# Prologue reschedule in phase 1: GpSimd root forming and the similarity inverse, and VectorE row statistics and the normalized similarity matrix

A Trainium2 kernel in raw Bass, reviewed for correctness before it was run.

## The reference

~~~python
import numpy as np
import jax
import jax.numpy as jnp
def _softmax(x, axis=-1):
    return jax.nn.softmax(x, axis=axis)
def _gelu(x):
    return jax.nn.gelu(x, approximate=True)
def _silu(x):
    return jax.nn.silu(x)
def _sigmoid(x):
    return jax.nn.sigmoid(x)
def _layernorm(x, axis=-1, eps=1e-05):
    m = jnp.mean(x, axis=axis, keepdims=True)
    v = jnp.var(x, axis=axis, keepdims=True)
    return (x - m) / jnp.sqrt(v + eps)
def _scatter_add(tgt, idx, src, axis=0):
    return tgt.at[idx].add(src)
def _segment_sum(src, seg, n):
    return jax.ops.segment_sum(src, seg, n)
kernel_name = 'mk_lm_tower_d1_tok_ids1024_r4_c5c45f'
def setup_inputs(seed: int=0):
    np.random.seed(seed)
    _w = jnp.asarray
    def _rec_inputs():
        import jax
        import jax.numpy as jnp
        _rk = jax.random.key(seed)
        x = jax.random.randint(jax.random.fold_in(_rk, 1), (64, 128), 0, 12500, jnp.int32)
        return x
    x = _rec_inputs()
    def _L0_tok_setup():
        import jax, jax.numpy as jnp
        import numpy as np
        VOCAB = 12500
        EMBED_DIM = 256
        HALF = EMBED_DIM // 2
        BATCH, SEQ = (32, 512)
        key = jax.random.key(seed)
        ks = jax.random.split(key, 7)
        token_ids = jax.random.randint(ks[0], (BATCH, SEQ), 0, VOCAB)
        token_table = jax.random.normal(ks[1], (VOCAB, HALF), dtype=jnp.float32)
        op_table = jax.random.normal(ks[2], (10, HALF), dtype=jnp.float32)
        var_table = jax.random.normal(ks[3], (10, HALF), dtype=jnp.float32)
        const_table = jax.random.normal(ks[4], (10, HALF), dtype=jnp.float32)
        struct_table = jax.random.normal(ks[5], (10, HALF), dtype=jnp.float32)
        special_table = jax.random.normal(ks[6], (VOCAB - 40, HALF), dtype=jnp.float32)
        return {'token_ids': token_ids, 'token_table': token_table, 'op_table': op_table, 'var_table': var_table, 'const_table': const_table, 'struct_table': struct_table, 'special_table': special_table}
    _L0_tok_all = _L0_tok_setup()
    _L0_tok_in = {k: v for k, v in _L0_tok_all.items() if k in ('token_table', 'op_table', 'var_table', 'const_table', 'struct_table', 'special_table')}
    del _L0_tok_all
    def _L0_attn_setup():
        import jax, jax.numpy as jnp
        import numpy as np
        B, S, E, H = (4, 1024, 256, 16)
        D = E // H
        def _phi(x):
            return jax.nn.elu(x) + 1.0
        key = jax.random.key(seed)
        k1, k2, k3 = jax.random.split(key, 3)
        x = jax.random.normal(k1, (B, S, E), dtype=jnp.float32)
        W_qkv = jax.random.normal(k2, (E, 3 * E), dtype=jnp.float32) * E ** (-0.5)
        b_qkv = jnp.zeros((3 * E,), dtype=jnp.float32)
        W_proj = jax.random.normal(k3, (E, E), dtype=jnp.float32) * E ** (-0.5)
        b_proj = jnp.zeros((E,), dtype=jnp.float32)
        return {'x': x, 'W_qkv': W_qkv, 'b_qkv': b_qkv, 'W_proj': W_proj, 'b_proj': b_proj}
    _L0_attn_all = _L0_attn_setup()
    _L0_attn_in = {k: v for k, v in _L0_attn_all.items() if k in ('W_qkv', 'b_qkv', 'W_proj', 'b_proj')}
    del _L0_attn_all
    def _L0_ffn_setup():
        import jax, jax.numpy as jnp
        import numpy as np
        import math
        HID, HD, E, MIN_E = (256, 128, 16, 2)
        B, T = (4, 512)
        IS_CAUSAL = True
        def _l2norm(x, axis):
            return x / jnp.sqrt(jnp.sum(x * x, axis=axis, keepdims=True) + 1e-12)
        def _gating(hidden_states, sim_matrix, gates):
            b, t, c = hidden_states.shape
            flat = hidden_states.reshape(b * t, c)
            logits = _l2norm(flat, -1) @ _l2norm(sim_matrix, 0) - jax.nn.sigmoid(gates)
            gated = jax.nn.relu(logits)
            mask = (gated > 0).astype(gated.dtype)
            inactive = jnp.sum(mask, axis=1) == 0
            _, top_idx = jax.lax.top_k(logits, MIN_E)
            fb = jnp.sum(jax.nn.one_hot(top_idx, E, dtype=mask.dtype), axis=1)
            mask = mask + inactive[:, None].astype(mask.dtype) * fb
            masked = jnp.where(mask > 0, gated, -jnp.inf)
            probs = jax.nn.softmax(masked, axis=-1)
            return probs
        key = jax.random.key(seed)
        ks = jax.random.split(key, 6)
        a_qkv = math.sqrt(6.0 / (HID + HD))
        a_o = math.sqrt(6.0 / (HD + HID))
        return {'hidden_states': jax.random.normal(ks[0], (B, T, HID), jnp.float32), 'sim_matrix': jax.random.normal(ks[1], (HID, E), jnp.float32), 'gates': jnp.zeros((E,), jnp.float32), 'q_proj': jax.random.uniform(ks[2], (E, HID, HD), jnp.float32, -a_qkv, a_qkv), 'k_proj': jax.random.uniform(ks[3], (E, HID, HD), jnp.float32, -a_qkv, a_qkv), 'v_proj': jax.random.uniform(ks[4], (E, HID, HD), jnp.float32, -a_qkv, a_qkv), 'o_proj': jax.random.uniform(ks[5], (E, HD, HID), jnp.float32, -a_o, a_o)}
    _L0_ffn_all = _L0_ffn_setup()
    _L0_ffn_in = {k: v for k, v in _L0_ffn_all.items() if k in ('sim_matrix', 'gates', 'q_proj', 'k_proj', 'v_proj', 'o_proj')}
    del _L0_ffn_all
    return {'x': x, 'L0_tok_token_table': _L0_tok_in['token_table'], 'L0_tok_op_table': _L0_tok_in['op_table'], 'L0_tok_var_table': _L0_tok_in['var_table'], 'L0_tok_const_table': _L0_tok_in['const_table'], 'L0_tok_struct_table': _L0_tok_in['struct_table'], 'L0_tok_special_table': _L0_tok_in['special_table'], 'L0_attn_W_qkv': _L0_attn_in['W_qkv'], 'L0_attn_b_qkv': _L0_attn_in['b_qkv'], 'L0_attn_W_proj': _L0_attn_in['W_proj'], 'L0_attn_b_proj': _L0_attn_in['b_proj'], 'L0_ffn_sim_matrix': _L0_ffn_in['sim_matrix'], 'L0_ffn_gates': _L0_ffn_in['gates'], 'L0_ffn_q_proj': _L0_ffn_in['q_proj'], 'L0_ffn_k_proj': _L0_ffn_in['k_proj'], 'L0_ffn_v_proj': _L0_ffn_in['v_proj'], 'L0_ffn_o_proj': _L0_ffn_in['o_proj']}
def reference(x, L0_tok_token_table, L0_tok_op_table, L0_tok_var_table, L0_tok_const_table, L0_tok_struct_table, L0_tok_special_table, L0_attn_W_qkv, L0_attn_b_qkv, L0_attn_W_proj, L0_attn_b_proj, L0_ffn_sim_matrix, L0_ffn_gates, L0_ffn_q_proj, L0_ffn_k_proj, L0_ffn_v_proj, L0_ffn_o_proj):
    import jax
    import jax.numpy as jnp
    def _L0_tok_ref(token_ids, token_table, op_table, var_table, const_table, struct_table, special_table):
        import jax, jax.numpy as jnp
        import numpy as np
        VOCAB = 12500
        EMBED_DIM = 256
        HALF = EMBED_DIM // 2
        BATCH, SEQ = (32, 512)
        token_embeds = token_table[token_ids]
        cat_table = jnp.concatenate([op_table, var_table, const_table, struct_table, special_table], axis=0)
        category_embeds = cat_table[token_ids]
        return jnp.concatenate([token_embeds, category_embeds], axis=-1)
    def _L0_attn_ref(x, W_qkv, b_qkv, W_proj, b_proj):
        import jax, jax.numpy as jnp
        import numpy as np
        B, S, E, H = (4, 1024, 256, 16)
        D = E // H
        def _phi(x):
            return jax.nn.elu(x) + 1.0
        b, s, _ = x.shape
        qkv = (x @ W_qkv + b_qkv).reshape(b, s, 3, H, D)
        q, k, v = (qkv[:, :, 0], qkv[:, :, 1], qkv[:, :, 2])
        pq, pk = (_phi(q), _phi(k))
        kv = jnp.einsum('bshd,bshm->bhmd', pk, v)
        z = 1.0 / (jnp.einsum('bshd,bhd->bsh', pq, pk.sum(axis=1)) + 1e-06)
        attn = jnp.einsum('bshd,bhmd,bsh->bshm', pq, kv, z)
        attn = attn.reshape(b, s, H * D)
        _proj = attn @ W_proj + b_proj
        return attn
    def _L0_ffn_ref(hidden_states, sim_matrix, gates, q_proj, k_proj, v_proj, o_proj):
        import jax, jax.numpy as jnp
        import numpy as np
        import math
        HID, HD, E, MIN_E = (256, 128, 16, 2)
        B, T = (4, 512)
        IS_CAUSAL = True
        def _l2norm(x, axis):
            return x / jnp.sqrt(jnp.sum(x * x, axis=axis, keepdims=True) + 1e-12)
        def _gating(hidden_states, sim_matrix, gates):
            b, t, c = hidden_states.shape
            flat = hidden_states.reshape(b * t, c)
            logits = _l2norm(flat, -1) @ _l2norm(sim_matrix, 0) - jax.nn.sigmoid(gates)
            gated = jax.nn.relu(logits)
            mask = (gated > 0).astype(gated.dtype)
            inactive = jnp.sum(mask, axis=1) == 0
            _, top_idx = jax.lax.top_k(logits, MIN_E)
            fb = jnp.sum(jax.nn.one_hot(top_idx, E, dtype=mask.dtype), axis=1)
            mask = mask + inactive[:, None].astype(mask.dtype) * fb
            masked = jnp.where(mask > 0, gated, -jnp.inf)
            probs = jax.nn.softmax(masked, axis=-1)
            return probs
        b, t, c = hidden_states.shape
        rw = _gating(hidden_states, sim_matrix, gates).reshape(b, t, E)
        q = jnp.einsum('btc,ech,bte->bth', hidden_states, q_proj, rw)
        k = jnp.einsum('btc,ech,bte->bth', hidden_states, k_proj, rw)
        v = jnp.einsum('btc,ech,bte->bth', hidden_states, v_proj, rw)
        scale = 1.0 / math.sqrt(HD)
        scores = jnp.einsum('bqh,bkh->bqk', q, k) * scale
        if IS_CAUSAL:
            causal = jnp.tril(jnp.ones((t, t), dtype=bool))
            scores = jnp.where(causal[None], scores, -jnp.inf)
        attn = jax.nn.softmax(scores, axis=-1)
        ao = jnp.einsum('bqk,bkh->bqh', attn, v)
        out = jnp.einsum('bth,ehc,bte->btc', ao, o_proj, rw)
        return out
    h = _L0_tok_ref(x, L0_tok_token_table, L0_tok_op_table, L0_tok_var_table, L0_tok_const_table, L0_tok_struct_table, L0_tok_special_table)
    h = h + _L0_attn_ref(_layernorm(h, axis=-1), L0_attn_W_qkv, L0_attn_b_qkv, L0_attn_W_proj, L0_attn_b_proj)
    h = h + _L0_ffn_ref(_layernorm(h, axis=-1), L0_ffn_sim_matrix, L0_ffn_gates, L0_ffn_q_proj, L0_ffn_k_proj, L0_ffn_v_proj, L0_ffn_o_proj)
    return h
_drawn_inputs = setup_inputs
def setup_inputs(seed=0):
    import zlib
    import numpy as np
    out = dict(_drawn_inputs(seed))
    spreads = {'L0_attn_b_qkv': (0.0, 0.1), 'L0_attn_b_proj': (0.0, 0.1), 'L0_ffn_gates': (0.0, 0.1)}
    factors = {'L0_tok_op_table': 3.738,
     'L0_tok_var_table': 4.105,
     'L0_tok_const_table': 2.805,
     'L0_tok_struct_table': 3.463}
    for name, (base, spread) in spreads.items():
        noise = np.random.default_rng([zlib.crc32(name.encode()), seed]).standard_normal(out[name].shape)
        drawn = base * np.exp(spread * noise) if base else spread * noise
        out[name] = jnp.asarray(drawn.astype(out[name].dtype))
    for name, factor in factors.items():
        out[name] = (out[name] * factor).astype(out[name].dtype)
    return out
~~~

## The kernel before

This version passed the check below.

Parts that the change does not touch are left out, as marked.

~~~python
from contextlib import ExitStack
import concourse.bass as bass
from concourse import mybir
F32 = mybir.dt.float32
F32R = mybir.dt.float32r
I32 = mybir.dt.int32
U32 = mybir.dt.uint32
ALU = mybir.AluOpType
ACT = mybir.ActivationFunctionType
AX_X = mybir.AxisListType.X
P = 128
LN_EPS = 1e-5
NORM_EPS = 1e-12
DEN_EPS = 1e-6
MASKED = -1.0e30
P1_STEPS = ["ln1_stats", "ln1_moments", "ln2_stats", "ln2_moments", "roots_in", "roots", "centers", "x1_normed", "x1_turned", "x1_T", "x1_lo", "qk_product", "v_product", "qk_negative", "qk_exp", "v_copied",
            "phi", "phi_q_turned", "kv_product", "phi_q_T", "kv_masked", "attn_sums", "attn_den", "attn_z",
            "attn", "h2", "x2_normed", "x2_turned", "x2_T", "logits_product"]
GATE_STEPS = ["gate_scaled", "earlier_rows", "rank_product", "ranks", "position_index"]
P2_STEPS = ["pair_turned", "pair_hi", "pair_lo", "pair_product", "pair_copied"]
DENSE_STEPS = ["dense_stats", "dense_moments", "dense_eps", "dense_root", "dense_x2", "dense_turned", "dense_hi",
               "dense_lo"]
P3_STEPS = ["pair_picked", "first_row", "qkv_sum", "heads_turned", "heads_T", "scores",
            "scores_negmax", "probs", "probs_rsum", "o_weights", "probs_turned", "probs_T", "ao_product",
            "aoT_hi", "aoT_lo", "v_sum", "out_sum"]
class Tile:
    def __init__(self, c, j=None, turns=None):
        self.c, self.j = c, j
# ... lines 29 to 32 left out
        self.turns, self.eighth = turns, None
        if turns is not None or j is None:
            self.eighth = c // 8 if j is None else turns + c // 8
    def shift(self, k):
        return Tile(self.c + k, self.j, self.turns)
    @property
    def exists(self):
        return self.j is not None or self.c >= 0
    def inside(self, n):
        return self.j is not None or 0 <= self.c < n
def run(eng, step, first, last, low, high, turn=4):
    for c in range(first, low):
        step(Tile(c))
    with eng.Fori(0, (high + 1 - low) // turn) as j:
        for k in range(turn):
            step(Tile(low + k, j) if turn == 4 else Tile(low + k, j * 2, j))
    for c in range(high + 1, last + 1):
        step(Tile(c))
def build(nc, x, token_table, op_table, var_table, const_table, struct_table, special_table,
          W_qkv, b_qkv, W_proj, b_proj, sim_matrix, gates, q_proj, k_proj, v_proj, o_proj, out):
    B, T = x.shape
    HALF = token_table.shape[1]
    C = 2 * HALF
    CH = C // P
    E = gates.shape[0]
    HD = q_proj.shape[2]
    Y = 3 * HD
    D = 16
    HG = P // D
    G = C // P
    KVW = P + 2
    NUMW = P + HG
    N_SMALL = sum(t.shape[0] for t in (op_table, var_table, const_table, struct_table))
    N_SPECIAL = special_table.shape[0]
    HALF_SCALE = float(HD) ** -0.25
    REGION = (B + 1) * T
    PAIR_TILES = 2 * B + E
    COPIES, COPY_FROM, COPY_STEPS = 10, -7, 14
    WEIGHTS_FROM, DUMMIES_FROM = 7, 20
    JOINED_FROM = 14
    QUAD = 4
    GROUPS = [(t, QUAD) for t in range(0, B - 8, QUAD)] + [(t, 2) for t in range(B - 8, B, 2)]
    N_ROOTS = B + 3
    N_X2, N_RAW = 10, 4
    LAST_STEP = B + 3
    BIAS_LOW = 32
    OSLOT = E // 2
    POOL_SLOTS = (0, 3, 6)
    DVE_SLOTS = [s for s in range(OSLOT) if s not in POOL_SLOTS]
    assert T == P and HD == P and C == 2 * P and E == 16 and B == 4 * E and PAIR_TILES % 8 == 0
    category = nc.dram_tensor("small_table", [N_SMALL, HALF], F32, kind="Internal").ap()
    embed = nc.dram_tensor("embed_table", [N_SMALL + N_SPECIAL, C], F32, kind="Internal").ap()
    sorted_x = nc.dram_tensor("sorted_x", [E * REGION + E * P, C], F32, kind="Internal").ap()
    sorted_y = nc.dram_tensor("sorted_y", [PAIR_TILES * P, Y], F32, kind="Internal").ap()
    h2_rows = nc.dram_tensor("h2_rows", [B, T, C], F32, kind="Internal").ap()
    with ExitStack() as ctx:
        def sb(name, shape, dt=F32):
            return ctx.enter_context(nc.sbuf_tensor(name, shape, dt))
        def sem(name):
            return ctx.enter_context(nc.semaphore(name))
# ... lines 93 to 127 left out
        h2 = [sb(f"h2_{p}", [P, C]) for p in range(2)]
        stats = sb("stats", [P, 4, 6])
        moments = sb("moments", [P, N_ROOTS, 2, 2])
        roots_in = sb("roots_in", [P, N_ROOTS, 3])
# ... lines 132 to 210 left out
        banks = [ctx.enter_context(nc.psum_tensor(f"bank{b}", [P, 512], F32)) for b in range(8)]
# ... lines 212 to 241 left out
        consts_ready = sem("consts_ready")
        setup_v = sem("setup_v")
        setup_own = sem("setup_own")
        setup_p = sem("setup_p")
# ... lines 246 to 269 left out
        N_CONSTS = 16
# ... lines 271 to 299 left out
        def o_weight_at(i):
            return 3 * E + i.c - 8 if i.j is None and 8 <= i.c < 8 + E else None
        def scatter_done(eng, t):
            if t >= 0:
# ... lines 304 to 310 left out
        def landed_quarter(eng, by_four, tile, dmas=1):
            if tile.exists:
                eng.wait_ge(by_four[tile.q], tile.quarter * (16 * dmas) + 16 * dmas)
        def rows_landed(eng, t):
            n = t // 4 + 1
            eng.wait_ge(rows_gathered[t % 4], 16 * (n + min(n, (JOINED_FROM - t % 4 + 3) // 4)))
# ... lines 317 to 331 left out
        def run1(eng, step):
            for c in range(-7, LAST_STEP + 1):
                step(Tile(c))
        def run2(eng, step):
            for c in range(-8, PAIR_TILES + 1):
                step(Tile(c))
        def run3(eng, step):
            for c in range(-4, B + 1):
                step(Tile(c))
        def fill_regions(eng, half):
            eng.wait_ge(fill_ready, 1)
            n = E // 2
            at = nc.values_load_multi_w_load_instructions(
                fill_i[0:1, half * n:(half + 1) * n], engines=(eng.engine,), min_val=0, max_val=E * REGION - P,
                skip_runtime_bounds_check_because="a region's start and at most B * T counted rows")[1]
            for row in at:
                eng.dma_start(sorted_x[bass.ds(row, P), :], zeros[:, :]).then_inc(regions_filled, 16)
# ... lines 349 to 384 left out
        def _(sp):
# ... lines 386 to 396 left out
            def step1(i):
                at = i.c - COPY_FROM
                if at == 0:
                    landed_quarter(sp, special_gathered, Tile(1))
                if 0 <= at < COPY_STEPS:
                    for part in range(at * 2 * COPIES // COPY_STEPS, (at + 1) * 2 * COPIES // COPY_STEPS):
# ... lines 403 to 432 left out
            def sorted_way():
                rows = {}
                def step2(i):
                    early = i.shift(N_RAW)
                    if i.j is None and o_weight_at(early) is not None:
                        load_weight(sp, o_weight_at(early))
                    tile = i.shift(8)
# ... lines 440 to 449 left out
                    tile = i.shift(-1)
                    if tile.inside(PAIR_TILES) and tile.p:
                        after(sp, "pair_copied", tile)
                        first, buf = tile.shift(-1), y_buf[tile.c % 8 // 4]
# ... lines 454 to 459 left out
            def dense_way():
# ... lines 461 to 468 left out
                def token_tile(t, first):
                    if not first:
                        sp.wait_ge(done["dense_x2"], t)
                    sp.dma_start(row_x[:, 1, :], h2_rows[t]).then_inc(dense_loaded, 16)
# ... lines 473 to 491 left out
        def _(pool):
# ... lines 493 to 531 left out
                               base=D - 1, pattern=[[D, HG]], channel_multiplier=-1).then_inc(consts_ready, 1)
            pool.wait_ge(consts_ready, N_CONSTS)
            pool.wait_ge(setup_v, 2)
            waits_taken = [0]
            def take_wait():
                n = waits_taken[0] % 8
                waits_taken[0] += 1
                pool.tensor_tensor(waiter[:, n:n + 1], ones[:, 0:1], ones[:, 0:1], ALU.add)
            def in_parts(tile):
                return tile.j is None and 0 <= tile.c < JOINED_FROM
            def offsets(index):
                return bass.IndirectOffsetOnAxis(ap=index, axis=0)
            def special_rows(tile):
                if in_parts(tile):
                    pool.indirect_dma_start(out=h[tile.c % 8][:, HALF:C], out_offset=None, in_=special_table,
                                            in_offset=offsets(ids[:, tile.c, 1:2]),
                                            bounds_check=N_SPECIAL - 1, oob_is_err=False
                                            ).then_inc(special_gathered[tile.q], 16)
            def token_rows(tile):
                if in_parts(tile):
                    pool.indirect_dma_start(out=h[tile.c % 8][:, 0:HALF], out_offset=None, in_=token_table,
                                            in_offset=offsets(ids[:, tile.c, 0:1])
                                            ).then_inc(rows_gathered[tile.q], 16)
            def small_rows(tile):
                if in_parts(tile):
                    if tile.c == 0:
                        pool.wait_ge(small_loaded, 64)
                    landed_quarter(pool, special_gathered, tile)
                    pool.indirect_dma_start(out=h[tile.c % 8][:, HALF:C], out_offset=None,
                                            in_=category,
                                            in_offset=offsets(ids[:, tile.c, 0:1]),
                                            bounds_check=N_SMALL - 1, oob_is_err=False
                                            ).then_inc(rows_gathered[tile.q], 16)
            def form_roots(row):
                if 0 <= row < N_ROOTS:
                    pool.wait_ge(done["roots_in"], row + 1)
                    pool.tensor_tensor(roots[:, row, :], roots_in[:, row, :], minus_half[:, 0:3], ALU.pow
                                       ).then_inc(done["roots"], 1)
            def step1(i):
                gather = i.shift(7)
                ramp = i.c in (-5, -4)
                if i.c == -7:
                    special_rows(gather)
                if not ramp and i.c != -3:
                    form_roots(i.c + 4)
                if i.c == -3:
                    pool.tensor_tensor(sim_inv[:, :], sim_norm[:, :], minus_half[:, :], ALU.pow
                                       ).then_inc(setup_p, 1)
                token_rows(gather)
                if ramp:
                    form_roots(i.c + 5)
                small_rows(gather)
                special_rows(gather.shift(1))
                if gather.inside(B) and not in_parts(gather):
                    if gather.c == JOINED_FROM:
                        pool.wait_ge(rows_joined, 16 * (2 * COPIES + 4))
                    pool.indirect_dma_start(out=h[gather.c % 8], out_offset=None, in_=embed,
                                            in_offset=offsets(ids[:, gather.c, 0:1])
                                            ).then_inc(rows_gathered[gather.q], 16)
                for t in scatters_at(i.c):
                    quad_done(pool, "position_index", group_of(t))
                    for n in range(2):
                        if n and len(scatters_at(i.c)) == 1 and i.shift(2).inside(B):
                            after(pool, "h2", i.shift(2))
                        pool.indirect_dma_start(out=sorted_x, out_offset=offsets(position_u[:, t, n:n + 1]),
                                                in_=x2[t % N_X2], in_offset=None
                                                ).then_inc(scattered[t % N_X2], 16)
            run1(pool, step1)
            def sorted_way():
                rows = pair_in_x[:, :, :].rearrange("p b n -> p (b n)")
                term, total = [pqT[:, g, :] for g in range(2)], kvm[:, 0, 0:2 * B]
                count = 0
                for e in range(1, E):
                    if e > 2:
                        pool.wait_ge(pairs_placed, count - 1)
                    pool.tensor_scalar(term[e % 2], rows, float(e * REGION), y_step[:, e:e + 1],
                                       ALU.is_ge, ALU.mult).then_inc(pairs_placed, 1)
                    pool.wait_ge(pairs_placed, count + 1)
                    pool.tensor_tensor(total, rows if e == 1 else total, term[e % 2], ALU.add
                                       ).then_inc(pairs_placed, 1)
                    count += 2
                pool.wait_ge(pairs_placed, count)
                pool.tensor_copy(pair_at[:, :, :].rearrange("p b n -> p (b n)"), total).then_inc(pairs_placed, 1)
                pool.wait_ge(pairs_placed, count + 1)
            def dense_way():
                def token_tile(t, first):
                    pool.wait_ge(done["dense_moments"], t + 1)
                    pool.tensor_tensor(roots_in[:, 0, 0:1], moments[:, 0, 0, 1:2], eps[:, 0:1], ALU.add
                                       ).then_inc(done["dense_eps"], 1)
                    pool.wait_ge(done["dense_eps"], t + 1)
                    pool.tensor_tensor(roots[:, 0, 0:1], roots_in[:, 0, 0:1], minus_half[:, 0:1], ALU.pow
                                       ).then_inc(done["dense_root"], 1)
                every_tile(pool, token_tile)
# ... lines 625 to 663 left out
        def _(act):
# ... lines 665 to 723 left out
            def sorted_way():
                act.wait_ge(weights_v, 3)
                act.activation(gates_open[:, :], gap[:, :], ACT.Exp).then_inc(weights_a, 1)
                def step2(i):
                    tile = i.shift(2)
                    if tile.inside(PAIR_TILES):
                        after(act, "pair_product", tile.shift(-4))
                        after(act, "pair_turned", tile)
                        act.copy(split[tile.q][0][:, :, :].rearrange("p c t -> p (c t)"),
                                 ps_turn[tile.p][:, 0:C]).then_inc(done["pair_hi"], 1)
                    if i.inside(PAIR_TILES) and i.p:
                        y_landed(act, i.shift(-8))
                        after(act, "pair_copied", i.shift(-1))
                        after(act, "pair_product", i)
                        act.copy(y_buf[i.c % 8 // 4][:, i.q, :], ps_y[i.q][:, 0:Y]
                                 ).then_inc(done["pair_copied"], 1)
                    if o_weight_at(i) is not None:
                        weight_hi(act, o_weight_at(i))
                run2(act, step2)
# ... lines 743 to 796 left out
        def _(dve):
            dve.wait_ge(ids_loaded, 16)
            dve.tensor_copy(ids_rows_f[:, :], ids_rows[:, :]).then_inc(setup_v, 1)
            dve.wait_ge(setup_t, 1)
            dve.tensor_copy(ids_f[:, :], ps_x1[:, 0:B]).then_inc(setup_own, 1)
# ... lines 802 to 806 left out
            dve.scalar_tensor_tensor(ids[:, :, 1], ids_f[:, :], float(N_SMALL), ids_low[:, :],
                                     ALU.subtract, ALU.add).then_inc(setup_v, 1)
            dve.wait_ge(inputs_loaded, 64)
            dve.tensor_tensor(sim_sq[:, :, :], sim[:, :, :], sim[:, :, :], ALU.mult).then_inc(setup_v, 1)
            dve.wait_ge(setup_t, 2)
            dve.tensor_scalar(sim_norm[:, :], ps_qk[:, 0:E], NORM_EPS, None, ALU.add).then_inc(setup_v, 1)
            dve.wait_ge(setup_a, 2)
            last_row = slice(BIAS_LOW, BIAS_LOW + 1)
            dve.tensor_tensor(bias[last_row, :], bias_raw[last_row, :], bias[last_row, :].bitcast(F32),
                              ALU.subtract).then_inc(setup_v, 1)
            dve.tensor_scalar(gate_tmp[:, :], gate_bias[:, :], 1.0, None, ALU.add).then_inc(setup_own, 1)
            dve.wait_ge(setup_own, 3)
# ... lines 819 to 827 left out
            def experts_chosen(g):
# ... lines 829 to 831 left out
                ps = ps_logits[g % 2][:, 0:n, :]
                after(dve, "logits_product", Tile(first + n - 1))
                dve.tensor_tensor(energy[:, 0:n], roots[:, rows, 2], roots[:, rows, 1], ALU.mult
                                  ).then_inc(gate_own, gate_count("energy_part"))
# ... lines 836 to 857 left out
                numbers = over_quad(expert_no, n)
                dve.tensor_tensor(is_one[:, 0:n, :], numbers, top_at[:, tiles, 0:1].broadcast_to([P, n, E]),
                                  ALU.is_equal)
                dve.tensor_tensor(is_two[:, 0:n, :], numbers, top_at[:, tiles, 1:2].broadcast_to([P, n, E]),
                                  ALU.is_equal).then_inc(gate_own, gate_count(f"is_two {g}"))
            def rows_counted(g):
                first, n = GROUPS[g]
                quad_done(dve, "rank_product", g - 1)
                before = rows_before(g)
                if g:
                    dve.wait_ge(done["earlier_rows"], before - 1)
                    dve.tensor_copy(before_rows[:, 0, :], before_rows[:, GROUPS[g - 1][1], :].bitcast(F32)
                                    ).then_inc(done["earlier_rows"], 1)
                gate_wait(f"is_two {g}")
                dve.tensor_tensor(top_two[:, 0:n, :], is_one[:, 0:n, :], is_two[:, 0:n, :], ALU.add
                                  ).then_inc(gate_own, gate_count("top_two"))
                gate_wait("top_two")
                for t in range(n):
                    if before + t:
                        dve.wait_ge(done["earlier_rows"], before + t)
                    dve.tensor_tensor(before_rows[:, t + 1, :], before_rows[:, t, :].bitcast(F32),
                                      top_two[:, t, :].bitcast(F32), ALU.add).then_inc(done["earlier_rows"], 1)
            def rows_placed(g):
                first, n = GROUPS[g]
                tiles = slice(first, first + n)
                quad_done(dve, "rank_product", g)
                dve.tensor_tensor(ranks[:, 0:n, :], ps_rank[:, 0:n, :], over_quad(region_start, n), ALU.add
                                  ).then_inc(done["ranks"], 1)
                quad_done(dve, "ranks", g)
                dve.tensor_tensor(picked[:, 0, 0:n, :], ranks[:, 0:n, :], is_one[:, 0:n, :], ALU.mult
                                  ).then_inc(gate_own, gate_count("place_one"))
                dve.tensor_tensor(picked[:, 1, 0:n, :], ranks[:, 0:n, :], is_two[:, 0:n, :], ALU.mult
                                  ).then_inc(gate_own, gate_count("place_two"))
                gate_wait("place_one")
                dve.tensor_reduce(pair_in_x[:, tiles, 0], picked[:, 0, 0:n, :], AX_X, ALU.add)
                gate_wait("place_two")
                dve.tensor_reduce(pair_in_x[:, tiles, 1], picked[:, 1, 0:n, :], AX_X, ALU.add
                                  ).then_inc(gate_own, gate_count("position"))
                gate_wait("position")
                dve.tensor_copy(position_u[:, tiles, :], pair_in_x[:, tiles, :]).then_inc(done["position_index"], 1)
            def step1(i):
                if i.c == -2:
                    dve.wait_ge(setup_p, 1)
                    dve.scalar_tensor_tensor(simn[:, :, :], sim[:, :, :], float(C) ** -0.5,
                                             sim_inv[:, :].unsqueeze(1).broadcast_to([P, CH, E]), ALU.mult, ALU.mult
                                             ).then_inc(setup_v, 1)
                x1_tile, attn_tile, phi_tile, ln1_tile, stats_tile = [i.shift(n) for n in (4, 2, 3, 5, 6)]
                row = i.c + 4
                if 0 <= row < N_ROOTS:
                    dve.wait_ge(done["roots"], row + 1)
                    dve.scalar_tensor_tensor(centers[:, row, :], moments[:, row, :, 0], -1.0, roots[:, row, 0:2],
                                             ALU.mult, ALU.mult).then_inc(done["centers"], 1)
                for n in weights_at(i.c - 1):
                    weight_lo(dve, n)
                if phi_tile.inside(B):
                    after(dve, "kv_product", phi_tile.shift(-1))
                    after(dve, "qk_exp", phi_tile)
                    dve.scalar_tensor_tensor(phi[:, :], ps_qk[:, :], 0.0, qk_e[:, :], ALU.max, ALU.add
                                             ).then_inc(done["phi"], 1)
                if attn_tile.inside(B):
                    after(dve, "attn_sums", attn_tile)
                    dve.tensor_scalar(den[:, :, :], ps_sums[:, :, P:NUMW], DEN_EPS, None, ALU.add
                                      ).then_inc(done["attn_den"], 1)
                if attn_tile.inside(B):
                    after(dve, "attn_den", attn_tile)
                    dve.reciprocal(zden[:, :, :], den[:, :, :]).then_inc(done["attn_z"], 1)
                if attn_tile.inside(B):
                    after(dve, "attn_z", attn_tile)
                    dve.tensor_tensor(attn[:, :].rearrange("p (g h d) -> p g h d", g=G, d=D),
                                      ps_sums[:, :, 0:P].rearrange("p g (h d) -> p g h d", d=D),
                                      zden[:, :, :].unsqueeze(3).broadcast_to([P, G, HG, D]), ALU.mult
                                      ).then_inc(done["attn"], 1)
                if x1_tile.inside(B):
                    after(dve, "x1_T", x1_tile)
                    dve.tensor_tensor(x1T_s[1], ps_x1[:, 0:C], x1T_s[0].bitcast(F32), ALU.subtract
                                      ).then_inc(done["x1_lo"], 1)
                if ln1_tile.inside(B):
                    after(dve, "ln1_stats", ln1_tile)
                    dve.bn_aggr(moments[:, ln1_tile.c, 0, :], stats[:, 2 * i.p, :]).then_inc(done["ln1_moments"], 1)
                if attn_tile.inside(B):
                    landed_half(dve, h2_stored, attn_tile.shift(-2))
                    after(dve, "x2_normed", attn_tile.shift(-2))
                    after(dve, "attn", attn_tile)
                    dve.tensor_tensor(h2[attn_tile.p][:, :], h[attn_tile.c % 8], attn[:, :], ALU.add
                                      ).then_inc(done["h2"], 1)
                if phi_tile.inside(B):
                    after(dve, "attn_sums", phi_tile.shift(-1))
                    after(dve, "kv_product", phi_tile)
                    dve.tensor_tensor(kvm[:, :, 0:P], ps_kv[:, :, 0:P],
                                      head_mask[:, :].unsqueeze(1).broadcast_to([P, G, P]), ALU.mult)
                    dve.tensor_tensor(kvm[:, :, P:NUMW], ps_kv[:, :, P:P + 1].broadcast_to([P, G, HG]),
                                      head_of_row[:, :].unsqueeze(1).broadcast_to([P, G, HG]), ALU.mult
                                      ).then_inc(done["kv_masked"], 1)
                if attn_tile.inside(B):
                    after(dve, "h2", attn_tile)
                    dve.bn_stats(stats[:, 2 * i.p + 1, :], h2[attn_tile.p][:, :]).then_inc(done["ln2_stats"], 1)
                    after(dve, "ln2_stats", attn_tile)
                    dve.bn_aggr(moments[:, attn_tile.c + 3, 1, :], stats[:, 2 * i.p + 1, :]
                                ).then_inc(done["ln2_moments"], 1)
                row = i.c + 5
                if 0 <= row < N_ROOTS:
                    after(dve, "ln1_moments", Tile(min(row, B - 1)))
                    after(dve, "ln2_moments", attn_tile)
                    dve.tensor_scalar(roots_in[:, row, 0:2], moments[:, row, :, 1], LN_EPS, None, ALU.add)
                    dve.tensor_scalar(roots_in[:, row, 2:3], moments[:, row, 1, 1:2], LN_EPS * NORM_EPS / C, None,
                                      ALU.add).then_inc(done["roots_in"], 1)
                for back, piece in ((3, rows_placed), (2, rows_counted), (1, experts_numbered), (0, experts_chosen)):
                    g = group_at(i.c - back)
                    if g is not None:
                        piece(g)
                if i.c == -5:
                    dve.wait_ge(setup_a, 4)
                    dve.tensor_tensor(w_attn_s[1], w_attn[:, :, :], w_attn_s[0].bitcast(F32), ALU.subtract
                                      ).then_inc(setup_v, 1)
                if stats_tile.inside(B):
                    rows_landed(dve, stats_tile.c)
                    dve.bn_stats(stats[:, 2 * (1 - i.p), :], h[stats_tile.c % 8]).then_inc(done["ln1_stats"], 1)
            run1(dve, step1)
            chain = [0]
            def link(ins):
                chain[0] += 1
                ins.then_inc(table_v, 1)
                dve.wait_ge(table_v, chain[0])
            link(dve.tensor_reduce(third_max[:, :], top[:, :, 2], AX_X, ALU.max))
            dve.wait_ge(table_t, 1)
            link(dve.tensor_tensor(next_row[:, :], ps_count, region_start[:, :], ALU.add))
            dve.tensor_copy(fill_i[:, :], next_row[0:1, :]).then_inc(fill_ready, 1)
            link(dve.tensor_scalar(tiles_i[:, :], ps_count, float(P - 1), None, ALU.add))
            link(dve.tensor_scalar(tiles_i[:, :], tiles_i[:, :], P.bit_length() - 1, None,
                                   ALU.arith_shift_right))
            link(dve.tensor_copy(tiles_f[:, :], tiles_i[:, :]))
            link(dve.tensor_tensor_scan(tiles_cum[:, :], ones[:, 0:E], tiles_f[:, :], 0.0, ALU.mult, ALU.add))
            def over_tiles(t):
                return t[:, :].unsqueeze(1).broadcast_to([P, 2, E])
            link(dve.tensor_tensor(full[:, 0, :, :], over_tiles(tiles_cum),
                                   tile_no[:, :].unsqueeze(2).broadcast_to([P, 2, E]), ALU.is_le))
            link(dve.tensor_tensor(full[:, 1, :, :], full[:, 0, :, :], over_tiles(tiles_f), ALU.mult))
            link(dve.tensor_reduce(n_full[:, :, :], full[:, :, :, :], AX_X, ALU.add))
            link(dve.scalar_tensor_tensor(tab_tmp[:, 0:2], n_full[:, 1, :], float(-P), tile_row[:, :],
                                          ALU.mult, ALU.add))
            dve.tensor_scalar(tab[:, :, 0], n_full[:, 0, :], float(E - 1), None, ALU.min)
            link(dve.scalar_tensor_tensor(tab[:, :, 1], n_full[:, 0, :], float(REGION), tab_tmp[:, 0:2],
                                          ALU.mult, ALU.add))
            link(dve.tensor_tensor(before[:, :], tiles_cum[:, :], tiles_f[:, :], ALU.subtract))
            link(dve.scalar_tensor_tensor(y_shift[:, :], before[:, :], float(P), region_start[:, :], ALU.mult,
                                          ALU.subtract))
            link(dve.tensor_tensor(y_step[:, 1:E], y_shift[:, 1:E], y_shift[:, 0:E - 1], ALU.subtract))
            dve.wait_ge(table_t, 2)
            link(dve.tensor_reduce(flag_f[:, :], ps_qk[0:1, 0:P], AX_X, ALU.max))
            link(dve.tensor_scalar(flag_i[:, :], flag_f[:, :], 0.0, None, ALU.is_gt))
            dve.wait_ge(table_t, 3)
            link(dve.tensor_copy(tab_i[0:1, :, :].rearrange("p n t -> p (n t)"), ps_x1[0:1, 0:4 * P]))
            dve.sem_inc(tables_ready, 1)
            def routing_part(n):
                buf = (routing[:, :, :], wide[0])[n // 2 % 2]
                numbers = expert_no[:, :].unsqueeze(1).broadcast_to([P, B, E])
                dve.wait_ge(weights_v, 8 + n)
# ... lines 1015 to 1022 left out
            def sorted_way():
# ... lines 1024 to 1042 left out
                def step2(i):
                    tile = i.shift(2)
                    if tile.inside(PAIR_TILES):
                        after(dve, "pair_hi", tile)
                        hi, lo = [w[:, :, :].rearrange("p c t -> p (c t)") for w in split[tile.q]]
                        dve.tensor_tensor(lo, ps_turn[tile.p][:, 0:C], hi.bitcast(F32), ALU.subtract
                                          ).then_inc(done["pair_lo"], 1)
                    if i.inside(PAIR_TILES) and not i.p:
                        y_landed(dve, i.shift(-8))
                        after(dve, "pair_copied", i.shift(-1))
                        after(dve, "pair_product", i)
                        dve.tensor_copy(y_buf[i.c % 8 // 4][:, i.q, :], ps_y[i.q][:, 0:Y]
                                        ).then_inc(done["pair_copied"], 1)
                    if i.j is None and 0 <= i.c < 5:
                        routing_part(i.c)
                    if o_weight_at(i) is not None:
                        weight_lo(dve, o_weight_at(i))
                run2(dve, step2)
            def dense_way():
# ... lines 1062 to 1089 left out
                def token_tile(t, first):
                    now = routing[:, bass.ds(t, 1), :].rearrange("p o e -> p (o e)")
                    if not first:
                        dve.wait_ge(dense_stored, t * 16)
                    dve.wait_ge(dense_loaded, t * 16 + 16)
                    dve.bn_stats(stats[:, 0, :], row_x[:, 1, :]).then_inc(done["dense_stats"], 1)
                    dve.wait_ge(done["dense_stats"], t + 1)
                    dve.tensor_copy(tab_tmp[:, 0:1], ones[:, 0:1])
                    dve.bn_aggr(moments[:, 0, 0, :], stats[:, 0, :]).then_inc(done["dense_moments"], 1)
                    dve.wait_ge(done["dense_root"], t + 1)
                    dve.tensor_scalar(row_x[:, 0, :], row_x[:, 1, :], moments[:, 0, 0, 0:1], roots[:, 0, 0:1],
# ... lines 1101 to 1120 left out
            def add_slot(tile, s):
# ... lines 1122 to 1126 left out
                for j in range(2):
                    if k:
                        added_done(dve, tile, DVE_SLOTS[k - 1], j)
                    src, weight = ps_o[s % len(ps_o)][:, j * C:(j + 1) * C], rwo[tile.p][:, 2 * s + j:2 * s + j + 1]
                    if k == 0 and j == 1:
                        ins = dve.tensor_scalar(acc[1][:, :], src, weight, None, ALU.mult)
                    else:
# ... lines 1134 to 1186 left out
        def _(pe):
# ... lines 1188 to 1200 left out
            pe.wait_ge(ident_ready, 2)
            pe.wait_ge(setup_v, 1)
            pe.transpose(ps_x1[:, 0:B], ids_rows_f[:, :], ident[0:B, 0:B]).then_inc(setup_t, 1)
            pe.wait_ge(consts_ready, N_CONSTS)
            pe.wait_ge(setup_v, 3)
            for c in range(CH):
                last = pe.matmul(ps_qk[:, 0:E], ones[:, :], sim_sq[:, c, :], start=(c == 0), stop=(c == CH - 1))
            last.then_inc(setup_t, 1)
            pe.wait_ge(attn_loaded, 16)
            pe.wait_ge(setup_a, 3)
            pe.wait_ge(setup_v, 5)
            def attn_product(tile, ps, lo, hi, name):
                pe.matmul(ps[:, 0:hi - lo], ones_r[:, :], bias[:, lo:hi], start=True, stop=False)
# ... lines 1214 to 1219 left out
            def step1(i):
                g = group_at(i.c - 3)
                if g is not None:
                    first, n = GROUPS[g]
                    pe.wait_ge(done["earlier_rows"], rows_before(g + 1) - 1)
                    after(pe, "attn", Tile(min(i.c + 1, B - 1)))
                    pe.matmul(ps_rank[:, 0:n, :], earlier_r[:, :], top_two[:, 0:n, :], start=True, stop=False)
                    pe.matmul(ps_rank[:, 0:n, :], ones_r[:, :], before_rows[:, 0:n, :], start=False, stop=True
# ... lines 1228 to 1237 left out
                if i.inside(B):
# ... lines 1239 to 1243 left out
                    if i.c == 0:
                        pe.wait_ge(setup_v, 7)
                    for c in range(CH):
                        last = pe.matmul(ps_logits[g % 2][:, t, :], halves(x2T)[c], simn[:, c, :],
# ... lines 1248 to 1273 left out
                if tile.inside(B):
                    after(pe, "phi", tile.shift(-1))
                    after(pe, "x1_lo", tile)
                    if tile.c == 0:
                        pe.wait_ge(setup_v, 6)
                    attn_product(tile, ps_qk, 0, 2 * C, "qk_product")
                tile = i.shift(4)
# ... lines 1281 to 1295 left out
            def sorted_way():
                pe.wait_ge(weights_lo, 3 * E)
                experts = {}
                def step2(i):
                    if i.inside(PAIR_TILES) and i.q == 0:
                        loaded = nc.values_load_multi_w_load_instructions(
                            tab_i[0:1, 0, bass.ds(i.t, 4)], engines=(pe.engine,), min_val=0, max_val=E - 1,
# ... lines 1303 to 1317 left out
            def dense_way():
                pe.wait_ge(weights_lo, 3 * E)
                def token_tile(t, first):
                    if not first:
                        pe.wait_ge(dense_added, t * E)
                    pe.wait_ge(done["dense_x2"], t + 1)
# ... lines 1324 to 1380 left out
_INS = ["x", "L0_tok_token_table", "L0_tok_op_table", "L0_tok_var_table", "L0_tok_const_table",
# ... lines 1382 to 1384 left out
def kernel(**inputs):
# ... lines 1386 to 1391 left out
    for name in _INS:
        a = _np.ascontiguousarray(inputs[name])
        arrays[f"in_{name}"] = a
        args.append(nc.dram_tensor(f"in_{name}", a.shape, _mybir.dt.from_np(a.dtype), kind="ExternalInput").ap())
    b, t = inputs["x"].shape
    c = 2 * inputs["L0_tok_token_table"].shape[1]
    args.append(nc.dram_tensor("out_h", (b, t, c), _mybir.dt.float32, kind="ExternalOutput").ap())
# ... lines 1399 to 1402 left out
~~~

## The change

The change reorders the warm-up steps of the phase 1 pipeline so that the first rows reach layer norm sooner. In steps -6 and -5 GpSimd issues the token and small-table gathers of the step before it waits for roots, and the inverse norm of the similarity matrix moves to step -1, with an explicit wait on `setup_v`. VectorE forms `simn` at step 0, just before the first logits need it. It also takes the statistics of row tile 1 in step -4, after the first `centers`, so that waiting for tile 1's gather no longer holds up tile 0.

~~~diff
--- before.py
+++ after.py
@@ -568,21 +568,23 @@
                     pool.tensor_tensor(roots[:, row, :], roots_in[:, row, :], minus_half[:, 0:3], ALU.pow
                                        ).then_inc(done["roots"], 1)
             def step1(i):
                 gather = i.shift(7)
-                ramp = i.c in (-5, -4)
                 if i.c == -7:
                     special_rows(gather)
-                if not ramp and i.c != -3:
+                if i.c in (-3, -2):
+                    form_roots(i.c + 5)
+                elif i.c >= 0:
                     form_roots(i.c + 4)
-                if i.c == -3:
+                token_rows(gather)
+                small_rows(gather)
+                if i.c in (-6, -5):
+                    form_roots(i.c + 6)
+                special_rows(gather.shift(1))
+                if i.c == -1:
+                    pool.wait_ge(setup_v, 4)
                     pool.tensor_tensor(sim_inv[:, :], sim_norm[:, :], minus_half[:, :], ALU.pow
                                        ).then_inc(setup_p, 1)
-                token_rows(gather)
-                if ramp:
-                    form_roots(i.c + 5)
-                small_rows(gather)
-                special_rows(gather.shift(1))
                 if gather.inside(B) and not in_parts(gather):
                     if gather.c == JOINED_FROM:
                         pool.wait_ge(rows_joined, 16 * (2 * COPIES + 4))
                     pool.indirect_dma_start(out=h[gather.c % 8], out_offset=None, in_=embed,
@@ -894,10 +896,13 @@
                 dve.tensor_reduce(pair_in_x[:, tiles, 1], picked[:, 1, 0:n, :], AX_X, ALU.add
                                   ).then_inc(gate_own, gate_count("position"))
                 gate_wait("position")
                 dve.tensor_copy(position_u[:, tiles, :], pair_in_x[:, tiles, :]).then_inc(done["position_index"], 1)
+            def row_stats(tile, slot):
+                rows_landed(dve, tile.c)
+                dve.bn_stats(stats[:, 2 * slot, :], h[tile.c % 8]).then_inc(done["ln1_stats"], 1)
             def step1(i):
-                if i.c == -2:
+                if i.c == 0:
                     dve.wait_ge(setup_p, 1)
                     dve.scalar_tensor_tensor(simn[:, :, :], sim[:, :, :], float(C) ** -0.5,
                                              sim_inv[:, :].unsqueeze(1).broadcast_to([P, CH, E]), ALU.mult, ALU.mult
                                              ).then_inc(setup_v, 1)
@@ -906,8 +911,10 @@
                 if 0 <= row < N_ROOTS:
                     dve.wait_ge(done["roots"], row + 1)
                     dve.scalar_tensor_tensor(centers[:, row, :], moments[:, row, :, 0], -1.0, roots[:, row, 0:2],
                                              ALU.mult, ALU.mult).then_inc(done["centers"], 1)
+                if i.c == -4:
+                    row_stats(Tile(1), 1)
                 for n in weights_at(i.c - 1):
                     weight_lo(dve, n)
                 if phi_tile.inside(B):
                     after(dve, "kv_product", phi_tile.shift(-1))
@@ -968,11 +975,10 @@
                 if i.c == -5:
                     dve.wait_ge(setup_a, 4)
                     dve.tensor_tensor(w_attn_s[1], w_attn[:, :, :], w_attn_s[0].bitcast(F32), ALU.subtract
                                       ).then_inc(setup_v, 1)
-                if stats_tile.inside(B):
-                    rows_landed(dve, stats_tile.c)
-                    dve.bn_stats(stats[:, 2 * (1 - i.p), :], h[stats_tile.c % 8]).then_inc(done["ln1_stats"], 1)
+                if stats_tile.inside(B) and i.c != -5:
+                    row_stats(stats_tile, 1 - i.p)
             run1(dve, step1)
             chain = [0]
             def link(ins):
                 chain[0] += 1
~~~

## The check

The check is the build for the chip, then a run in the instruction-level simulator with its race detector on. The run must end, and the outputs must be finite and agree with the reference within bounds. The ways it can end:

A. it passes
B. a data race: two accesses to the same memory (SBUF, PSUM or DRAM) that nothing orders, a PSUM bank conflict among them
C. a semaphore race: a wait that different increments can meet, or an increment or clear that is not ordered with a wait and can change what the wait sees
D. deadlock or hang: instructions wait on each other for ever, whether the build finds the cycle, the simulator stops, or the run times out
E. NaN or inf turns up in an output or on the way
F. wrong values: finite, but they differ from the reference by more than the check allows
G. a read of memory that was never written or still holds another tile's data, or an access out of bounds
H. the build refuses the kernel: no space, an operand or instruction that the hardware rules do not allow, or a check of the builder such as low-precision accumulation
I. the chip stops the program with an error

## The review, before the run

**Statistics slots, the riskiest place.** `stats` is [P, 4, 6]. Layer norm 1 uses indices 0 and 2, and layer norm 2 uses 1 and 3.

The steady rule is a write to `stats[:, 2 * (1 - i.p), :]` in step i. The read comes one step later through `dve.bn_aggr(moments[:, ln1_tile.c, 0, :], stats[:, 2 * i.p, :])`. The uses of `.p` elsewhere (`y_buf`, `tile.shift(-1)` on odd tiles) fit p = c % 2, and Python gives -5 % 2 = 1 and -4 % 2 = 0.

| Step | p | Before | After |
|---|---|---|---|
| -6 | 0 | tile 0 written to index 2 | same |
| -5 | 1 | tile 0 read from 2; tile 1 written to 0 | tile 0 read from 2; no statistics written |
| -4 | 0 | tile 1 read from 0; tile 2 written to 2 | `row_stats(Tile(1), 1)` writes 2; tile 1 read from 0; tile 2 written to 2 |
| -3 | 1 | tile 2 read from 2; tile 3 written to 0 | same |

Tile 1 is now written and read within step -4, so its slot must be `i.p` = 0. The call passes 1, which is the parity of the tile, whereas the ring places tile c at slot 1 - c % 2.

The aggregate for tile 1 therefore reads `stats[:, 0, :]`. Its first visible writer is tile 3 in step -3. The `ln1_stats` wait is satisfied, because it counts instructions and says nothing about the slot. Tile 1's real statistics sit in index 2 until tile 2 overwrites them unread.

Unless a hidden line clears `stats`, the simulator supplies NaN there. The mean and variance of tile 1 become NaN, followed by `roots_in`, `roots` and `centers` of row 1, then x1 and h2 of that tile. If `stats` were cleared, tile 1 would be normalized with false moments and give finite wrong values.

**Order on `stats`.** The early write to index 2 follows tile 0's aggregate. `after(dve, "ln1_moments", Tile(min(row, B - 1)))` in step -5 already waited for it. The same wait in step -4 separates tile 1's aggregate from later writes. No race is found here.

**Root counts.** `form_roots` now runs row 0 at -6, 1 at -5, 2 at -3, 3 at -2, and c + 4 from step 0. Rows 0 to 66 each occur once and in order, so `row + 1` still matches the `roots` count.

**Warm-up progress.**
- GpSimd waits for `roots_in` 1 at step -6, after issuing tile 1's gathers. VectorE supplies it at step -5 from tile 0 alone.
- Tile 1's rows are issued before that wait, so `rows_landed` at step -4 can be met. That wait is 32 on `rows_gathered[1]`.
- GpSimd's step -5 waits for `roots_in` 2, which VectorE produces at -4 before it needs tile 2. Tile 2 has been issued by then.
- Steps -3 and -2 follow the same pattern.

**Reuse of `h`.** Tile 8's special rows enter `h[0]` at step 0, after `form_roots(4)`. That needs `roots_in` 5, which VectorE forms after `ln2_moments` of tile 1, so h2 of tile 0 is complete. This is unchanged.

**Similarity matrix.** `sim_norm` is the fourth `setup_v` increment, so `pool.wait_ge(setup_v, 4)` is right. `w_attn_s[1]` stays the sixth and `simn` the seventh, matching TensorE's waits for 6 and 7. `setup_p` reaches 1 at GpSimd step -1 and VectorE waits for it at step 0.

A cycle would need VectorE step -1 to depend on TensorE work issued after its `setup_v` 7 wait in step 0. The hidden lines could place `kv_product` there, so a small doubt remains.

**Shapes and space.** No operand shape, dtype, PSUM bank or allocation changes.

The least trust belongs to the literal slot in `row_stats(Tile(1), 1)`. The remaining question is whether the tool reports the unwritten read itself or the NaN it yields. A NaN-filled memory favours the latter.

Chances: A 4%, B 2%, C 1%, D 7%, E 46%, G 30%, F 8%, H 1%, I 1%.

Forecast: E

## The result

The version read memory that it had not written, or went out of bounds.

~~~text
RuntimeError: Attempt to read data for sbuf tensor stats (id: 42) accessed memory that's uninitialized
~~~

## The repair

A later version passed the same check. Against the failing version:

~~~diff
--- before.py
+++ after.py
@@ -907,19 +907,19 @@
                                              sim_inv[:, :].unsqueeze(1).broadcast_to([P, CH, E]), ALU.mult, ALU.mult
                                              ).then_inc(setup_v, 1)
                 x1_tile, attn_tile, phi_tile, ln1_tile, stats_tile = [i.shift(n) for n in (4, 2, 3, 5, 6)]
                 row = i.c + 4
                 if 0 <= row < N_ROOTS:
                     dve.wait_ge(done["roots"], row + 1)
                     dve.scalar_tensor_tensor(centers[:, row, :], moments[:, row, :, 0], -1.0, roots[:, row, 0:2],
                                              ALU.mult, ALU.mult).then_inc(done["centers"], 1)
                 if i.c == -4:
-                    row_stats(Tile(1), 1)
+                    row_stats(Tile(1), 0)
                 for n in weights_at(i.c - 1):
                     weight_lo(dve, n)
                 if phi_tile.inside(B):
                     after(dve, "kv_product", phi_tile.shift(-1))
                     after(dve, "qk_exp", phi_tile)
                     dve.scalar_tensor_tensor(phi[:, :], ps_qk[:, :], 0.0, qk_e[:, :], ALU.max, ALU.add
                                              ).then_inc(done["phi"], 1)
                 if attn_tile.inside(B):
                     after(dve, "attn_sums", attn_tile)
~~~

## Why

**The fault.** The layer norm 1 statistics alternate between two places in `stats`, index 0 and index 2. The regular writer is `row_stats(stats_tile, 1 - i.p)`, which in step c stores tile c + 6 at index `2 * (1 - i.p)`. The reader is `dve.bn_aggr(moments[:, ln1_tile.c, 0, :], stats[:, 2 * i.p, :])`, which in step c reads tile c + 5. The write comes one step before the read, so the two parities agree. The definition of `.p` is left out; the arithmetic below takes it as c % 2, which fits its other uses and the repair.

The change takes tile 1 out of that order. `if stats_tile.inside(B) and i.c != -5:` drops its write from step -5, where `1 - i.p` was 0 and the place was index 0. The new call in step -4, `row_stats(Tile(1), 1)`, stores it through `stats[:, 2 * slot, :]`, which is index 2.

**Order of events on VectorE.**
- Step -6: tile 0 is stored at index 2.
- Step -5: tile 0 is aggregated from index 2, and no statistics are stored.
- Step -4: tile 1 is stored at index 2. The aggregate for tile 1 then reads `stats[:, 2 * i.p, :]` with `i.p` = 0, which is index 0.

Index 0 has had no write by then. Tile -1 in step -7 is not inside the range, step -5 is skipped, and the first regular write to index 0 is tile 3 in step -3. The dense path also writes `stats[:, 0, :]`, but it comes after the whole of phase 1. The read therefore meets bytes never written, and the tool stops with "accessed memory that's uninitialized" for `stats`.

The wait `after(dve, "ln1_stats", ln1_tile)` cannot catch this. Two stores have been counted by then, for tiles 0 and 1. The count shows that tile 1's statistics were computed, not where they were put.

**The repair.** Its single changed line, `row_stats(Tile(1), 0)`, stores tile 1 at index 0, where the aggregate of the same step reads it. This cures the fault: the aggregate gets tile 1's own statistics, and nothing was cleared or filled to satisfy the checker. The later stores still fit. Tile 2 goes to index 2 at the end of step -4, after tile 0 was aggregated in step -5. Tile 3 goes to index 0 in step -3; the wait on `ln1_moments` for tile 1 in step -4 comes before it.

The rest of the change is the same in the version that passed: the order of gathers and roots on GpSimd, `pool.wait_ge(setup_v, 4)`, and the move of `simn` to step 0. None of it took part in this failure.

**Not settled.** The message names the tensor but neither the instruction nor the index. The aggregate of tile 1 is the only read in the printed code that the change leaves without a writer, and the one-line repair agrees. What the outputs would have been had the read been allowed was not run.

## On a chip

Yes, by the code: the aggregate would take whatever bytes lie at index 0 of `stats`, so tile 1 would be normalized with a mean and variance that are not its own, while its real statistics are overwritten unread by tile 2. Nothing shown says what those SBUF bytes hold at the start of a kernel or that a chip would report the read, so the size of the error is open.

## The review in hindsight

The review found the cause and the exact literal. Its table of steps against slots decided it: tile 1 "must be `i.p` = 0. The call passes 1". It also saw that the `ln1_stats` wait "says nothing about the slot".

It chose the wrong letter, E instead of G. The step was "The remaining question is whether the tool reports the unwritten read itself or the NaN it yields. A NaN-filled memory favours the latter." That assumed the read would be let through and the NaN noticed further on. Its own trace showed that the aggregate's read of index 0 comes before that place's first write. The read of unwritten memory is thus the earliest faulty event, and any NaN in `moments` or `roots_in` can only follow from it. By order of events, G was the better forecast.

The remaining doubt about deadlock, which rested on lines left out, was not borne out: the repaired version keeps the same order of steps and passed.

## What to carry to other kernels

When one trip of an alternating buffer is moved to another step, work out the slot again from the reader's expression in the step where the reader runs; the parity of the item need not be the parity of its slot. Tabulate writer index and reader index for the moved trip and its neighbours. A semaphore that counts completed writes does not prove that the write went to the place that is read. If a place's first access is a read, the tool may stop there, as it did here, rather than at a value computed later.
